# A change to a kernel

A Trainium2 kernel in raw Bass. Each change is traced through the code before it is run; then its result is given, and at the end why.

## The inputs

The reference program's inputs, by name, type and shape:

~~~text
x: float32 [8, 192, 48, 48]
L0_conv_in_proj_w: float32 [768, 192]
L0_conv_conv_w: float32 [384, 1, 3, 3]
L0_conv_conv_b: float32 [384]
L0_conv_x_proj_w: float32 [4, 44, 384]
L0_conv_dt_w: float32 [4, 384, 12]
L0_conv_dt_b: float32 [4, 384]
L0_conv_A_logs: float32 [1536, 16]
L0_conv_Ds: float32 [1536]
L0_conv_ln_w: float32 [384]
L0_conv_ln_b: float32 [384]
L0_conv_out_proj_w: float32 [192, 384]
L1_conv_w_qkv: float32 [576, 192]
L1_conv_b_qkv: float32 [576]
L1_conv_w_dw: float32 [576, 1, 3, 3]
L1_conv_b_dw: float32 [576]
L1_conv_w_proj: float32 [192, 192]
L1_conv_b_proj: float32 [192]
L1_conv_temperature: float32 [4, 1, 1]
~~~

## The kernel

This version passes the check below. Parts that the changes do not touch are left out, as marked.

~~~python
from contextlib import ExitStack
import numpy as np
import concourse.bass as bass
from concourse import mybir
F32 = mybir.dt.float32
BF16 = mybir.dt.bfloat16
ALU = mybir.AluOpType
ACT = mybir.ActivationFunctionType
ds = bass.ds
NB, C, H, W = 8, 192, 48, 48
L = H * W
CP = 96
CT = C // CP
DI = 384
J = DI // 128
K, N, R = 4, 16, 12
CH = 8 * W
NC = L // CH
HP = H + 2
PAD = HP * HP
# ... lines 21 to 45 left out
NP, ND, NT = len(POOL_N), len(DVE_N), 3 * len(TURN_N)
# ... lines 47 to 76 left out
UK = 3
UC = UK * NC
UNIT_AT = (10, 14)
# ... lines 80 to 82 left out
def build(nc, t, out):
    ctx = ExitStack()
    with ctx:
        def sb(name, shape, dt=F32):
            return ctx.enter_context(nc.sbuf_tensor(name, shape, dt))
        def sem(name):
            return ctx.enter_context(nc.semaphore(name))
# ... lines 90 to 122 left out
        xn_d = nc.dram_tensor("x_normed", (NB + 2, CP, CT, L), F32, kind="Internal").ap()
        z_d = nc.dram_tensor("z_raw", (NB + 1, J, 128, L), F32, kind="Internal").ap()
        xi_d = nc.dram_tensor("x_padded", (NB + 1, J, 128, PAD), F32, kind="Internal").ap()
        xz = sb("xz", [CP, CT, CH])
        x_st = sb("x_st", [128, 10, HP])
        z_st = sb("z_st", [128, CH])
        hst = sb("hst", [128, N, J])
        gst = sb("gst", [CP, CT, 6, 6])
        gmv = sb("gmv", [CP, CT, 2])
        gdm = sb("gdm", [CP, CT])
        gd2 = sb("gd2", [CP, CT])
        gq = sb("gq", [CP, CT])
        gmean = sb("gmean", [CP, CT])
        glog = sb("glog", [CP, CT])
        grs = sb("grs", [CP, 2, CT])
        gnb = sb("gnb", [CP, 2, CT])
        area = sb("area", [128, AREA])
        ps = ctx.enter_context(nc.psum_tensor("ps", [128, 8, 512], F32))
        def ar(off, n, p0=0, p1=128):
            return area[p0:p1, off:off + n]
        u_v = ar(U, 2 * J * L).rearrange("p (o j l) -> p o j l", o=2, j=J)
        dts = ar(DTS, L)
        row_b = ar(ROWB, 2 * ROWS * CH).rearrange("p (s r l) -> p s r l", s=2, r=ROWS)
        row_c = ar(ROWC, 2 * ROWS * CH).rearrange("p (s r l) -> p s r l", s=2, r=ROWS)
        stage = ar(STG, 2 * L, 0, 4 * N).rearrange("p (o l) -> p o l", o=2)
        y_v = ar(Y, J * L).rearrange("p (j l) -> p j l", j=J)
        dlt = ar(DEL, 2 * JC).rearrange("p (b j l) -> p b j l", b=2, j=J)
        du = ar(DU, 2 * JC).rearrange("p (b j l) -> p b j l", b=2, j=J)
        dbu = ar(DBU, NH * JC).rearrange("p (b j l) -> p b j l", b=NH, j=J)
        hb = ar(HB, NH * JC).rearrange("p (b j l) -> p b j l", b=NH, j=J)
        ht = ar(HT, JC).rearrange("p (t c) -> p t c", t=3)
        c_t = ar(CT_T, 2 * MT * 32).rearrange("p (t n) -> p t n", n=32)
        xpad_l = [ar(i, PAD) for i in (XPAD, XPAD2)]
        xpads = [v.rearrange("p (h w) -> p h w", h=HP) for v in xpad_l]
        w_qkv = ar(WQ, CT * QT * 128, 0, CP).rearrange("p (t m) -> p t m", t=CT)
        w_pr = ar(WPR, PAIRS * C).rearrange("p (i c) -> p i c", i=PAIRS)
        z_first = ar(XS, J * L).rearrange("p (j l) -> p j l", j=J)
        xf = ar(XF, CT * L, 0, CP).rearrange("p (t l) -> p t l", t=CT)
        x_v = ar(X, CT * L, 0, CP).rearrange("p (t l) -> p t l", t=CT)
        xn1 = ar(XN1, CT * L, 0, CP).rearrange("p (t l) -> p t l", t=CT)
        z_v = ar(Z, J * L).rearrange("p (j l) -> p j l", j=J)
        sq_v = ar(SQ, J * L).rearrange("p (j l) -> p j l", j=J)
        q_v = ar(Q, PAIRS * L).rearrange("p (i l) -> p i l", i=PAIRS)
        kz = ar(KZ, PAIRS * L).rearrange("p (i l) -> p i l", i=PAIRS)
        v_v = ar(V, PAIRS * L).rearrange("p (i l) -> p i l", i=PAIRS)
        vt = ar(VT, PAIRS * MT * 128).rearrange("p (i m c) -> p i m c", i=PAIRS, m=MT)
        xp2 = [ar(XP2 + i * PADS, PAD).rearrange("p (h w) -> p h w", h=HP) for i in range(3)]
        kr = ar(KS, 2 * MT)
        kn = ar(KS + 2 * MT, PAIRS * 2 * MT).rearrange("p (i m) -> p i m", i=PAIRS)
        ksc = ar(KS + 6 * MT, PAIRS * 2 * MT).rearrange("p (i m) -> p i m", i=PAIRS)
        pb = ar(PB, 4 * QC).rearrange("p (b l) -> p b l", b=4)
        sqq = [ar(VT + L, L), ar(XP2, L)]
        sqk = [ar(V, L), ar(XP2 + L, L)]
        sum_rows = ar(SUMS, 128)
        consts = sem("consts")
        prepared = sem("prepared")
        exp_a = sem("exp_a")
        phase = sem("phase")
        passed = sem("passed")
        x_in = sem("x_in")
        stored = sem("stored")
        gn_v = sem("gn_v")
        gn_p = sem("gn_p")
        gn_a = sem("gn_a")
        w_at = sem("w_at")
        xn_out = sem("xn_out")
        xz_in = sem("xz_in")
# ... lines 190 to 195 stand in the diff
        in_mm = sem("in_mm")
        in_ev = sem("in_ev")
        pad0 = sem("pad0")
        conv = sem("conv")
        gel = sem("gel")
        uwh = sem("uwh")
        xp_mm = sem("xp_mm")
        xp_ev = sem("xp_ev")
        xp_dv = sem("xp_dv")
        rows_out = [sem("rows_out0"), sem("rows_out1")]
        b_in = [sem("b_in0"), sem("b_in1")]
        c_in = [sem("c_in0"), sem("c_in1")]
        c_ps = sem("c_ps")
        da = sem("da")
        scan = sem("scan")
        dbus = sem("dbus")
        carry = sem("carry")
        hcs = sem("hcs")
        hcp = sem("hcp")
        ysum = sem("ysum")
        ct_mm = sem("ct_mm")
        ct_cp = sem("ct_cp")
        turn_mm = sem("turn_mm")
        turn_cp = sem("turn_cp")
        turn_sum = sem("turn_sum")
        yev = sem("yev")
        dp_mm = sem("dp_mm")
        dp_rd = sem("dp_rd")
        dp_a = sem("dp_a")
        dp_v = sem("dp_v")
        dp_u = sem("dp_u")
        z_mm = sem("z_mm")
        z_ge = sem("z_ge")
        mu_mm = sem("mu_mm")
        cen = sem("cen")
        sqs = sem("sqs")
        var_mm = sem("var_mm")
        rsd = sem("rsd")
        nrm = sem("nrm")
        gate = sem("gate")
        o_mm = sem("o_mm")
        x1s = sem("x1s")
        qk_mm = sem("qk_mm")
        qk_ev = sem("qk_ev")
        cv2 = sem("cv2")
        kclr = sem("kclr")
        qsq = sem("qsq")
        n_mm = sem("n_mm")
        n_ac = sem("n_ac")
        k_v = sem("k_v")
        k_ac = sem("k_ac")
        qn = sem("qn")
        vt_mm = sem("vt_mm")
        vt_ev = sem("vt_ev")
        s_mm = sem("s_mm")
        ex = sem("ex")
        pv = sem("pv")
        o_ev = sem("o_ev")
        r_mm = sem("r_mm")
        r_ac = sem("r_ac")
        sums_in = sem("sums_in")
        on = sem("on")
        p_mm = sem("p_mm")
        x2s = sem("x2s")
        loads = [
            (w_in[:], t["w_in"]), (w_xp[:], t["w_xp"]), (w_dt[:], t["w_dt"]),
            (ident[:], t["ident"]), (a_neg[:], t["a_logs"]), (d_skip[:], t["ds"]), (w_cv[:], t["w_cv"]),
# ... lines 263 to 281 left out
        def snap(e, v):
            return v if isinstance(v, int) else e.snap(v)
        def conv_taps(e, base, i, done, src, dst, w, bias):
            base = snap(e, base + 18 * i)
            acc = dst.rearrange("p (h w) -> p h w", h=H)
# ... lines 287 to 295 left out
                        e.scalar_tensor_tensor(out=a, in0=x, scalar=w[:, i, tap:tap + 1], in1=a,
                                               op0=ALU.mult, op1=ALU.add).then_inc(done, 1)
        def conv_qkv(e, b, i):
            p, kind = divmod(i, 3)
            e.wait_ge(qk_ev, b * 36 + (6 * i + 6 + 2))
            conv_taps(e, b * 108, i, cv2, xp2[i % 3], (v_v[:, p], q_v[:, p], kz[:, p])[kind], w_dw, b_dw)
        def copy_vt(e, b, p, g):
            n = (min(4 * g + 4, MT) - 4 * g) * 128
            e.wait_ge(vt_mm, b * 10 + (5 * p + g + 1))
            e.activation(vt[:, p, 4 * g:min(4 * g + 4, MT)],
                         ps[:, 3 + g % 2, 0:n].rearrange("p (m c) -> p m c", c=128), ACT.Copy).then_inc(vt_ev, 1)
        def column_copy(e, b, j):
            wait_conv(e, b, J - 1)
            e.wait_ge(gel, b * 3 + (j + 1))
            return u_v[:, 1, j].rearrange("p (w h) -> p w h", w=W), u_v[:, 0, j].rearrange("p (h w) -> p w h", h=H)
        def walk(e, body):
            for k in range(K):
                last, nxt = ((k - 1, NC - 1) if k else None), ((k + 1, 0) if k < K - 1 else None)
                body(k, 0, 0, last, (k, 1))
                with e.Fori(0, 2) as cc:
                    c = e.snap(2 * cc)
                    body(k, c + 1, 1, (k, c), (k, c + 2))
                    body(k, c + 2, 0, (k, c + 1), (k, c + 3))
                body(k, NC - 1, 1, (k, NC - 2), nxt)
        def pos(k, c):
            return c * CH if k < 2 else (NC - 1) * CH - c * CH
        def rev(ap, k):
            return ap if k < 2 else ap[:, ::-1]
        def turn_at(m):
            for t, n in enumerate(TURN_N):
                if n + 1 <= m <= n + 3:
                    return n, 3 * t + m - n - 1, m - n - 1
            return None
        def ct_group(q):
            return q // 3, 8 * (q % 3), (8, 8, 2)[q % 3], (0, 1, 4, 5, 6, 7)[q]
        def y_chunk(k, c):
            if k % 2 == 0:
                return y_v[:, :, ds(pos(k, c), CH)]
            return y_v.rearrange("p j (h w) -> p j w h", h=H)[:, :, ds(c * 8 if k < 2 else (NC - 1) * 8 - c * 8, 8), :]
        def y_psum(k):
            p = ps[:, 5:8, 0:CH]
            return p if k % 2 == 0 else p.rearrange("p j (w h) -> p j w h", w=8)
        @block.sync
        def _(e):
            for dst, src in loads:
                e.dma_start(dst, src).then_inc(consts, 16)
            e.dma_start(xf, t["x"][0:1].rearrange("o (t p) l -> p (o t) l", p=CP)).then_inc(x_in, 16)
            def row_group(g, k, c, q, first, dst, landed):
                alone(e)
                e.dma_start(dst[:, q % 2], rows[k % 2:k % 2 + 1, 2 * N * (k // 2) + first + ROWS * q:
                                               2 * N * (k // 2) + first + ROWS * (q + 1), ds(pos(k, c), CH)]
                            .broadcast_to([128, ROWS, CH])).then_inc(landed[q % 2], 16)
            def b_group(g, k, c, q):
                e.wait_ge(dbus, g * 16 + (ROWS * q + ROWS))
                row_group(g, k, c, q, 0, row_b, b_in)
            def c_group(g, k, c, q):
                before = ROWS * ((q + 2) % 4) + ROWS
                e.wait_ge(hcp, g * NP + (NP * (q // 2) + sum(n < before for n in POOL_N)))
                alone(e)
                e.wait_ge(c_ps, g * ND + (ND * (q // 2) + sum(n < before for n in DVE_N)))
                row_group(g, k, c, q, N, row_c, c_in)
            def store_x(b, k, c):
# ... lines 358 to 370 stand in the diff
                e.dma_start(z_d[ds(b + 1, 1), k:k + 1].rearrange("o j p l -> p (o j l)")[:, ds(c * CH, CH)], z_st[:])\
                    .then_inc(z_out, 16)
            def load_x(b, k, c):
                e.wait_ge(unit_mm, b * 2 * UC + c * 2 + (2 * NC * k + 2))
                alone(e)
                e.dma_start(xz[:], xn_d[ds(b + 1, 1)].rearrange("o p t l -> p (o t) l")[:, :, ds(c * CH, CH)])\
                    .then_inc(xz_in, 16)
            def scan_rows(b):
                e.wait_ge(xn_out, b * 16 + 16)
                alone(e)
                e.wait_ge(xp_dv, b * 12 + 3)
                alone(e)
                e.dma_start(rows[0][:, 0:CH], stage[:, 0, 0:CH]).then_inc(rows_out[0], 16)
                e.wait_ge(rows_out[0], b * 32 + 16)
                alone(e)
                b_group(e.snap(b * 24), 0, 0, 0)
                e.wait_ge(xp_dv, b * 12 + 8)
                alone(e)
                e.dma_start(rows[0][:, CH:L], stage[:, 0, CH:L]).then_inc(rows_out[0], 16)
# ... lines 390 to 399 stand in the diff
                            e.wait_ge(z_out, b * 16 * UC + 16)
                            alone(e)
                            e.dma_start(z_v, z_d[ds(b, 1)].rearrange("o j p l -> p (o j) l")).then_inc(z_in, 16)
                        if q < 3:
                            b_group(g, k, c, q + 1)
                        elif nxt:
                            if not last:
                                e.wait_ge(rows_out[0], b * 32 + 32)
                                alone(e)
                            if nxt[0] != k and nxt[0] == 1:
                                e.wait_ge(rows_out[1], b * 16 + 16)
# ... lines 411 to 418 stand in the diff
                            e.dma_start(rows[1], stage[:, 1]).then_inc(rows_out[1], 16)
                walk(e, body)
            def image(b, nxt):
                scan_rows(b)
                e.wait_ge(phase, b * 8 + 4)
                e.dma_start(x_v, t["x"][ds(b, 1)].rearrange("o (t p) l -> p (o t) l", p=CP)).then_inc(x_in, 16)
                e.dma_start(w_qkv, t["w_qkv"]).then_inc(w_at, 16)
                e.dma_start(w_pr, t["w_pr"]).then_inc(w_at, 16)
                wait_cv2(e, b, QT - 1)
                e.dma_start(xf, t["x"][ds(nxt, 1)].rearrange("o (t p) l -> p (o t) l", p=CP)).then_inc(x_in, 16)
                e.wait_ge(gn_v, b * 2 * GN_OPS + 4 * GN_OPS)
                alone(e)
                e.dma_start(xn_d[ds(b + 2, 1)].rearrange("o p t l -> p (o t) l"), xf).then_inc(xn_out, 16)
                e.wait_ge(xi_out, b * 16 * UC + 16 * UC + 16)
# ... lines 433 to 438 stand in the diff
                        alone(e)
                    e.dma_start(xpad_l[j % 2], xi_d[ds(b + 1, 1), j:j + 1].rearrange("o j p l -> p (o j l)"))\
# ... lines 441 to 446 stand in the diff
            e.wait_ge(gn_v, 2 * GN_OPS)
            e.dma_start(xn_d[1:2].rearrange("o p t l -> p (o t) l"), xf).then_inc(xn_out, 16)
            with e.Fori(0, NB - 2) as b:
                image(b, b + 2)
                alone(e)
            for b in range(NB - 2, NB):
                image(b, NB - 1)
                alone(e)
            e.wait_ge(stored, (NB + 1) * 16)
        @block.tensor
        def _(e):
            e.wait_ge(consts, 16 * len(loads))
            e.wait_ge(prepared, 13)
            def group_sum(n, step):
                e.wait_ge(gn_v, n * GN_OPS + (14 + 4 * step))
                e.matmul(ps[0:CP, 5, 8 * step:8 * step + CT], gmat[:], (gq[:], gmv[:, :, 0])[step == 0],
                         start=True, stop=True).then_inc(gn_p, 1)
            group_sum(0, 0)
            group_sum(0, 1)
            e.wait_ge(gn_v, GN_OPS)
            for j in range(J):
                if j:
                    e.wait_ge(in_ev, 3 * j)
                for q in range(3):
                    for s in range(2):
                        for k in range(CT):
                            m = e.matmul(ps[:, 2 * q + s, 0:CH], w_in[:, k, j * 128:(j + 1) * 128],
                                         xf[:, k, (2 * q + s) * CH:(2 * q + s + 1) * CH], start=k == 0, stop=k == CT - 1)
                    m.then_inc(in_mm, 1)
            e.wait_ge(in_ev, 9)
            for j in range(J):
                for c in range(NC):
                    e.wait_ge(z_ge, 6 * j + c + 1)
                    for k in range(CT):
                        m = e.matmul(ps[:, c, 0:CH], w_in[:, k, DI + j * 128:DI + (j + 1) * 128],
                                     xf[:, k, c * CH:(c + 1) * CH], start=k == 0, stop=k == CT - 1)
                    m.then_inc(z_mm, 1)
            e.wait_ge(z_ge, 24)
            group_sum(1, 0)
            group_sum(1, 1)
            e.wait_ge(gn_v, 2 * GN_OPS)
            def front(b):
                def x_proj(o, c):
                    if c == 0:
                        e.wait_ge(gel if o == 0 else uwh, b * 3 + 3)
                    if o == 0 or c >= 2:
                        e.wait_ge(xp_ev, b * 12 + (6 * o + c + 1))
                        e.wait_ge(xp_dv, b * 12 + (6 * o + c + 1))
                    for j in range(J):
                        m = e.matmul(ps[:, 2 * o + c % 2, 0:CH], w_xp[:, j, o], u_v[:, o, j, c * CH:(c + 1) * CH],
                                     start=j == 0, stop=j == J - 1)
                    m.then_inc(xp_mm, 1)
                def turn_c(o):
                    e.wait_ge(xp_ev, b * 12 + (6 * o + 8))
                    e.wait_ge(xp_dv, b * 12 + (6 * o + 8))
                    if o == 1:
                        e.wait_ge(dp_v, b * 72 + 3)
                    alone(e)
                    for q in range(3 * o, 3 * o + 3):
                        _, t0, n, bank = ct_group(q)
                        for i in range(n):
                            t = t0 + i
# ... lines 509 to 516 left out
                        for j in range(J):
                            e.matmul(ps[:, 5 + j, 0:CH], w_dt[64:128, 0, j * 128:(j + 1) * 128], dts[64:128, 0:CH],
                                     start=True, stop=True).then_inc(dp_mm, 1)
                for c in range(NC):
                    x_proj(1, c)
                    if c == 1:
                        turn_c(0)
                turn_c(1)
            def scan_phase(b):
                def delta_tile(k, c, j, bank=0):
                    e.matmul(ps[:, bank, 0:CH], w_dt[:, k, j * 128:(j + 1) * 128], dts[:, ds(pos(k, c), CH)],
                             start=True, stop=True).then_inc(dp_mm, 1)
                e.wait_ge(ct_cp, b * GM + GM)
                def turn(g, m):
                    n, at, tt = turn_at(m)
                    if tt == 0:
                        e.wait_ge(scan, g * 48 + (3 + 3 * n + 3))
                    e.wait_ge(turn_cp, g * NT + (NT + at))
                    for j in range(J):
                        i = e.matmul(ps[:, 0, j * 128:(j + 1) * 128], hb[:, n % NH, j, tt * 128:(tt + 1) * 128],
                                     ident[:], is_transpose=True)
                    i.then_inc(turn_mm, 1)
                def turned_sum(g, m):
                    n, at, tt = turn_at(m)
                    e.wait_ge(turn_cp, g * NT + (NT + at + 1))
                    for j in range(J):
                        i = e.matmul(ps[:, 5 + j, tt * 128:(tt + 1) * 128], ht[:, tt, j * 128:(j + 1) * 128], ident[:],
                                     start=False, stop=False)
                    i.then_inc(turn_sum, 1)
                def state_sum(g, i):
                    if i in POOL_N:
                        e.wait_ge(hcp, g * NP + (NP + POOL_N.index(i) + 1))
                    else:
                        e.wait_ge(hcs, g * ND + (1 + DVE_N.index(i) + 1))
                    for j in range(J):
                        if i == 0:
                            e.wait_ge(yev, g * 3 + (j + 1))
                        m = e.matmul(ps[:, 5 + j, 0:CH], ident[:], hb[:, i % NH, j], start=i == 0, stop=i == N - 1)
                    m.then_inc(ysum, 1)
                def slot(g, m):
                    for i in SUM_ORDER:
                        if SUM_AT[i] == m and i in POOL_N:
                            state_sum(g, i)
                    if turn_at(m):
                        turn(g, m)
                    if turn_at(m - 1):
                        turned_sum(g, m - 1)
                    for i in SUM_ORDER:
                        if SUM_AT[i] == m and i in DVE_N:
                            state_sum(g, i)
                def unit(k, h, gd, i):
                    e.wait_ge(hcs, gd + (1 + DVE_N.index((8, 12)[i]) + 1))
                    e.wait_ge(xz_in, h * 16 + 16)
                    for t in range(CT):
                        at = i * DI + k * 128
                        m = e.matmul(ps[:, 1, 0:CH], w_in[:, t, at:at + 128], xz[:, t], start=t == 0, stop=t == CT - 1)
                    m.then_inc(unit_mm, 1)
                def body(k, c, par, last, nxt):
                    g = e.snap(b * 24 + (c + k * NC))
                    gd = e.snap(g * ND)
                    h = e.snap(b * UC + (c + k * NC)) if k < UK else None
                    for m in range(N):
                        j = DELTA_AT.get(m) if nxt else None
# ... lines 580 to 590 stand in the diff
                                e.matmul(ps[:, 5 + j, 0:CH], d_diag[:, j], u_v[:, 0, j, ds(pos(k, c), CH)],
                                         start=False, stop=False)
                            else:
                                e.matmul(y_psum(k)[:, j], ident[:], y_chunk(k, c)[:, j], start=False, stop=False)
                walk(e, body)
                g = e.snap(b * 24 + 23)
                slot(g, N)
                slot(g, N + 1)
            def back(b):
                alone(e)
                with e.Fori(0, 3) as cc:
                    for s in range(2):
                        e.wait_ge(cen, b * 6 + cc * 2 + (s + 1))
                        for j in range(J):
                            m = e.matmul(ps[:, 6 + s, 0:CH], mean_m[:], y_v[:, j, ds(cc * 2 * CH + s * CH, CH)],
                                         start=j == 0, stop=j == J - 1)
                        m.then_inc(mu_mm, 1)
                def variance(c):
                    e.wait_ge(sqs, b * 6 + (c + 1))
                    e.wait_ge(nrm, b * 18 + (3 * c + 3))
                    for j in range(J):
                        m = e.matmul(ps[:, c % 2, 0:CH], mean_m[:], sq_v[:, j, c * CH:(c + 1) * CH],
                                     start=j == 0, stop=j == J - 1)
                    m.then_inc(var_mm, 1)
                def out_proj(c):
                    e.wait_ge(gate, b * 18 + (3 * c + 3))
                    for h in range(CT):
                        e.wait_ge(x1s, b * 12 + (2 * c + h + 1))
                        for j in range(J):
                            m = e.matmul(ps[0:CP, 2 + 2 * (c % 2) + h, 0:CH], w_out[:, j, h * CP:(h + 1) * CP],
                                         y_v[:, j, c * CH:(c + 1) * CH], start=j == 0, stop=j == J - 1)
                        m.then_inc(o_mm, 1)
                for c in range(NC):
                    variance(c)
                    if c >= 2:
                        out_proj(c - 2)
                out_proj(NC - 2)
                out_proj(NC - 1)
            def attention(b):
                group_sum(b * 2 + 2, 0)
                group_sum(b * 2 + 2, 1)
                e.wait_ge(gn_v, b * 2 * GN_OPS + 3 * GN_OPS)
                e.wait_ge(w_at, b * 32 + 32)
                alone(e)
                def qkv(i):
                    with e.Fori(0, 3) as cc:
                        for s in range(2):
                            e.wait_ge(qk_ev, b * 36 + cc * 2 + (6 * i + s + 1))
                            for k in range(CT):
                                m = e.matmul(ps[:, 6 + s, 0:CH], w_qkv[:, k, i * 128:(i + 1) * 128],
                                             xn1[:, k, ds(cc * 2 * CH + s * CH, CH)], start=k == 0, stop=k == CT - 1)
                            m.then_inc(qk_mm, 1)
                def transpose_v(p, g):
                    if g >= 2:
                        e.wait_ge(vt_ev, b * 10 + (5 * p + g - 1))
                    for m in range(4 * g, min(4 * g + 4, MT)):
                        i = e.matmul(ps[:, 3 + g % 2, (m % 4) * 128:(m % 4) * 128 + 128],
                                     v_v[:, p, m * 128:(m + 1) * 128], ident[:], is_transpose=True)
                    i.then_inc(vt_mm, 1)
                def q_norm(p, c):
                    if c == 0:
                        e.wait_ge(qsq, b * 4 + 2 * p + 1)
                    if c >= 2:
# ... lines 654 to 746 left out
            with e.Fori(0, NB) as b:
# ... lines 748 to 754 left out
        def _(e):
# ... lines 756 to 772 left out
            for s, v in ((xp_dv, 2), (scan, 3), (hcs, 1), (yev, 3), (cen, 2), (x1s, 4), (x2s, 4), (nrm, 6), (stored, 16), (unit_mm, 2), (xi_out, 16),
# ... lines 774 to 801 left out
            def conv_tiles(b, first=False):
                for j in range(J):
                    if first:
                        e.wait_ge(pad0, 3)
# ... lines 806 to 853 left out
            def scan_phase(b):
                def body(k, c, par, last, nxt):
                    g = e.snap(b * 24 + (c + k * NC))
                    g16, g48, gd = e.snap(g * 16), e.snap(g * 48), e.snap(g * ND)
                    for i in range(N):
# ... lines 859 to 861 left out
                        if free in TURN_N:
                            e.wait_ge(turn_mm, g * NT + ((NT, 0)[before] + 3 * TURN_N.index(free) + 3))
                        else:
                            e.wait_ge(ysum, g * NS + ((NS, 0)[before] + SUM_ORDER.index(free) + 1))
# ... lines 866 to 870 left out
                        if i == 0 and last:
# ... lines 872 to 876 left out
                def times_c(g, i):
                    if i not in DVE_N:
                        return
                    d = DVE_N.index(i)
# ... lines 881 to 883 left out
                    e.tensor_tensor(hb[:, i % NH], hb[:, i % NH], ps[:, 1:2, 0:CH].broadcast_to([128, J, CH]),
# ... lines 885 to 887 left out
            def back(b):
                alone(e)
                with e.Fori(0, 3) as cc:
                    for s in range(2):
                        o = y_v[:, :, ds(cc * 2 * CH + s * CH, CH)]
                        e.wait_ge(mu_mm, b * 6 + cc * 2 + (s + 1))
                        e.tensor_tensor(o, o, ps[:, 6 + s:7 + s, 0:CH].broadcast_to([128, J, CH]),
# ... lines 895 to 981 left out
            with e.Fori(0, NB) as b:
# ... lines 983 to 989 left out
        def _(e):
# ... lines 991 to 1017 left out
            def softplus(g, par, k, op, j, bank=1, h=None):
# ... lines 1019 to 1028 left out
                else:
# ... lines 1030 to 1032 left out
                    if bank == 1 and j == 2:
                        e.wait_ge(hcs, g * ND + (1 + DVE_N.index(8) + 1 - ND))
# ... lines 1035 to 1046 left out
                    e.activation(u_v[:, 0, j], u_v[:, 0, j], ACT.Gelu).then_inc(gel, 1)
                e.preload_act_table_set("natural_log_exp_and_others")
                g0 = e.snap(b * 24)
                e.wait_ge(z_out, b * 16 * UC + 16)
                e.wait_ge(xn_out, b * 16 + 16)
                dt_rows(0, 0)
                dt_rows(0, 1)
                for j in range(J):
                    softplus(g0, 0, 0, "x", j, 5 + j)
                for n, (_, op, j) in enumerate(SOFT):
                    if n % 2 == 0 and n < 8:
                        dt_rows(0, 2 + n // 2)
                    softplus(g0, 0, 0, op, j, 5 + j)
                for c in range(NC):
                    dt_rows(1, c)
            def scan_phase(b):
                def hold_state(k, c, i):
                    src = zeros[:] if isinstance(c, int) and c == NC - 1 else hb[:, i % NH, :, CH - 1 if k < 2 else 0]
                    e.activation(hst[:, i], src, ACT.Copy).then_inc(carry, 1)
                def c_copy(g, i, nxt, h=None):
                    if i not in DVE_N:
                        return
                    if nxt and i == 2:
                        e.wait_ge(dp_rd, g * 3 + (3 + 1))
                    if h is not None and i == 14:
                        e.wait_ge(unit_ev, h * 2 + 2)
                    if nxt and i in (5, 8, 11):
                        e.wait_ge(dp_v, g * 3 + (3 + (i - 2) // 3))
                    d = DVE_N.index(i)
                    q = i // ROWS
                    e.wait_ge(c_in[q % 2], g * 32 + (16 * (q // 2) + 16))
                    e.wait_ge(hcs, g * ND + (d + 1))
                    e.activation(ps[:, 1, 0:CH], row_c[:, q % 2, i % ROWS], ACT.Copy).then_inc(c_ps, 1)
                def turned_product(g, k, c, m):
                    n, at, tt = turn_at(m)
                    t = c * 3 if k < 2 else (NC - 1) * 3 - c * 3
                    e.wait_ge(turn_mm, g * NT + (NT + at + 1))
                    e.wait_ge(turn_sum, g * NT + (NT + at - 2))
                    e.activation(ht[:, tt], ps[:, 0, 0:CH], ACT.Copy,
                                 scale=c_t[:, ds(t + (k % 2 * MT + tt), 1), k // 2 * N + n]).then_inc(turn_cp, 1)
                def unit_out(h, i):
                    e.wait_ge(unit_mm, h * 2 + (2 + i + 1))
                    e.wait_ge(xi_out if i == 0 else z_out, h * 16 + 16)
                    if i == 0:
                        e.activation(x_st[:, 1:9, 1:1 + W], ps[:, 1, 0:CH].rearrange("p (h w) -> p h w", w=W),
                                     ACT.Copy).then_inc(unit_ev, 1)
                    else:
                        e.activation(z_st[:], ps[:, 1, 0:CH], ACT.Copy).then_inc(unit_ev, 1)
                def store_y(g, k, c, j):
                    e.wait_ge(ysum, g * NS + 2 * NS)
                    e.wait_ge(turn_sum, g * NT + 2 * NT)
                    e.activation(y_chunk(k, c)[:, j], y_psum(k)[:, j], ACT.Copy).then_inc(yev, 1)
                e.wait_ge(xp_dv, b * 12 + 14)
                e.wait_ge(ct_cp, b * GM + GM)
                def body(k, c, par, last, nxt):
                    g = e.snap(b * 24 + (c + k * NC))
                    g16, g48 = e.snap(g * 16), e.snap(g * 48)
                    h = e.snap(b * UC + (c + k * NC)) if k < UK else None
                    e.wait_ge(dp_v, g * 3 + 3)
                    for i in range(N):
                        if nxt and i == 3:
                            e.wait_ge(dbus, g16 + 8)
                        for j in range(J):
# ... lines 1110 to 1117 stand in the diff
                                store_y(g - 1, *last, j + 1)
                            if j == 1 and i < 2 and last:
                                turned_product(g - 1, *last, N - 1 + i)
                            elif j == 1 and turn_at(i - 1):
                                turned_product(g, k, c, i - 1)
                        if i == 0 and last:
                            hold_state(*last, N - 1)
# ... lines 1125 to 1130 stand in the diff
                            c_copy(g, i - 1, nxt, h)
                        if i == 2 and last:
                            if k == 0:
                                e.wait_ge(rows_out[0], b * 32 + 32)
                                e.wait_ge(rows_out[1], b * 16 + 16)
                            store_y(g - 1, *last, 0)
                        if nxt:
                            for at, op, j in SOFT:
                                if at == i and op != "ln":
                                    softplus(g + 1, 1 - par, nxt[0], op, j)
                walk(e, body)
                e.wait_ge(scan, b * 1152 + (1152 + 3))
                hold_state(K - 1, NC - 1, N - 1)
                g = e.snap(b * 24 + 23)
                c_copy(g, N - 1, None)
                turned_product(g, K - 1, NC - 1, N - 1)
                turned_product(g, K - 1, NC - 1, N)
                for j in range(J):
                    store_y(g, K - 1, NC - 1, j)
            def back(b):
                alone(e)
                e.preload_act_table_set("gelu_and_others")
                e.wait_ge(z_in, b * 16 + 16)
                for j in range(J):
                    e.activation(z_v[:, j], z_v[:, j], ACT.Gelu).then_inc(z_ge, 1)
                e.preload_act_table_set("natural_log_exp_and_others")
                with e.Fori(0, 3) as cc:
                    for s in range(2):
                        e.wait_ge(cen, b * 6 + cc * 2 + (s + 3))
                        e.activation(sq_v[:, :, ds(cc * 2 * CH + s * CH, CH)], y_v[:, :, ds(cc * 2 * CH + s * CH, CH)],
                                     ACT.Square).then_inc(sqs, 1)
                with e.Fori(0, 3) as cc:
                    for s in range(2):
                        e.wait_ge(var_mm, b * 6 + cc * 2 + (s + 1))
                        e.activation(ps[:, s, 0:CH], ps[:, s, 0:CH], ACT.Ln, bias=eps5[:]).then_inc(rsd, 1)
                        e.wait_ge(rsd, b * 12 + cc * 4 + (2 * s + 1))
                        e.activation(ps[:, s, 0:CH], ps[:, s, 0:CH], ACT.Exp, scale=-0.5).then_inc(rsd, 1)
            def attention(b):
                group_std(b * 2 + 2, 1)
                def pad_qkv(i):
                    if i >= 3:
                        wait_cv2(e, b, i - 3)
                    alone(e)
                    with e.Fori(0, 3) as cc:
                        for s in range(2):
                            e.wait_ge(qk_mm, b * 36 + cc * 2 + (6 * i + s + 1))
                            e.activation(xp2[i % 3][:, ds(cc * 16 + (8 * s + 1), 8), 1:1 + W],
                                         ps[:, 6 + s, 0:CH].rearrange("p (h w) -> p h w", w=W),
                                         ACT.Identity, bias=b_qkv[:, i:i + 1]).then_inc(qk_ev, 1)
                def root(x, y, z, w, done, n):
                    e.activation(y, x, ACT.Relu, bias=ntiny[:]).then_inc(done, 1)
                    e.wait_ge(done, n + 1)
                    e.activation(z, y, ACT.Ln, scale=65536.0, bias=stiny[:]).then_inc(done, 1)
                    e.wait_ge(done, n + 2)
                    e.activation(w, z, ACT.Exp, scale=-0.5, bias=ln_shift[:]).then_inc(done, 1)
                def q_norm(p, c):
                    e.wait_ge(n_mm, b * 14 + (7 * p + c + 1))
                    s = ps[:, c % 2, 0:CH]
                    root(s, s, s, sqq[p][:, c * CH:(c + 1) * CH], n_ac,
                         b * 36 + (18 * p + 3 * c))
                def invert_sums(p, c):
                    s = ps[:, 6 - 4 * p + c % 2, 0:CH]
# ... lines 1193 to 1200 left out
                for p in range(PAIRS):
# ... lines 1202 to 1230 left out
                    with e.Fori(0, 3) as c:
# ... lines 1232 to 1241 left out
                        e.activation(q_v[:, p, ds(c * QC, QC)].rearrange("p (s l) -> p s l", s=2),
# ... lines 1243 to 1245 left out
            with e.Fori(0, NB) as b:
# ... lines 1247 to 1253 left out
        def _(e):
# ... lines 1255 to 1258 left out
            def clear_border(v):
                e.memset(v[..., 0:1, :], 0.0)
                e.memset(v[..., HP - 1:HP, :], 0.0)
                e.memset(v[..., 1:HP - 1, 0:1], 0.0)
                return e.memset(v[..., 1:HP - 1, HP - 1:HP], 0.0)
            for v in xpads:
                clear_border(v).then_inc(pad0, 1)
            e.memset(x_st[:], 0.0).then_inc(pad0, 1)
            def front(b):
# ... lines 1268 to 1270 left out
                e.tensor_tensor(o, u, ones[:, 0:1, None].broadcast_to([128, W, H]), ALU.mult).then_inc(uwh, 1)
            def scan_phase(b):
                def delta_u(g, par, k, c):
                    e.wait_ge(dp_v, g * 3 + 3)
                    e.tensor_tensor(du[:, par], dlt[:, par], u_v[:, k % 2, :, ds(pos(k, c), CH)], ALU.mult)\
# ... lines 1276 to 1279 left out
                def delta_u_b(g, i, par):
                    q = i // ROWS
                    e.wait_ge(b_in[q % 2], g * 32 + (16 * (q // 2) + 16))
                    e.tensor_tensor(dbu[:, i % NH], du[:, par],
                                    row_b[:, q % 2, i % ROWS:i % ROWS + 1].broadcast_to([128, J, CH]),
                                    ALU.mult).then_inc(dbus, 1)
                def times_c(g, i):
# ... lines 1287 to 1290 left out
                    e.tensor_tensor(hb[:, i % NH], hb[:, i % NH],
                                    row_c[:, q % 2, i % ROWS:i % ROWS + 1].broadcast_to([128, J, CH]),
# ... lines 1293 to 1295 left out
                def body(k, c, par, last, nxt):
# ... lines 1297 to 1313 left out
            def attention(b):
# ... lines 1315 to 1318 left out
                e.tensor_tensor(sum_rows.rearrange("p (h c) -> p h c", h=2), ssel[:, :, None].broadcast_to([128, 2, 64]),
                                ones[:, 0:1, None].broadcast_to([128, 2, 64]), ALU.mult).then_inc(sums_in, 1)
            with e.Fori(0, NB) as b:
# ... lines 1322 to 1328 left out
def layouts(i):
# ... lines 1330 to 1363 left out
    return {
        "x": i["x"].reshape(NB, C, L),
# ... lines 1366 to 1369 left out
        "ds": np.transpose(i["L0_conv_Ds"].reshape(K, J, 128), (2, 1, 0)),
# ... lines 1371 to 1379 left out
        "t_all": np.broadcast_to(temp, (128, HEADS)), "hones": hones, "hind": hind, "ssel": ssel,
        "sel": np.tile(np.eye(2 * N, dtype=f), (3, 1)),
    }
def kernel(**inputs):
# ... lines 1384 to 1391 left out
    out = nc.dram_tensor("out", (NB, C, L), F32, kind="ExternalOutput").ap()
    build(nc, t, out)
    r = _run(nc, [arrays], core_ids=[0])
    return r.results[0]["out"].reshape(NB, C, H, W)
~~~

## The check

Each version is built for the chip and then run in the instruction-level simulator with its race detector on. The run must end, and the outputs must be finite and agree with the reference within bounds. A version can fail by a data race, a semaphore race, a deadlock, NaN or inf, wrong values, a read of memory that it has not written, or a refusal by the build. The simulator fills memory that was never written with NaN and refuses most reads of bytes that still belong to an earlier tile.

## Change 1, to the kernel above

~~~diff
--- before.py
+++ after.py
@@ -190,6 +190,7 @@
         unit_mm = sem("unit_mm")
         unit_ev = sem("unit_ev")
         xi_out = sem("xi_out")
+        xi_top = sem("xi_top")
         xi_in = [sem("xi_in0"), sem("xi_in1")]
         z_out = sem("z_out")
         z_in = sem("z_in")
@@ -358,13 +359,9 @@
                 dst = xi_d[ds(b + 1, 1), k:k + 1].rearrange("o j p l -> p (o j l)")
                 e.wait_ge(unit_ev, b * 2 * UC + c * 2 + (2 * NC * k + 1))
                 alone(e)
-                if isinstance(c, int):
-                    r = 0 if c == 0 else 41
-                    e.dma_start(dst[:, r * HP:(r + 9) * HP], x_st[:, r > 0:(r > 0) + 9].rearrange("p h w -> p (h w)"))\
-                        .then_inc(xi_out, 16)
-                else:
-                    e.dma_start(dst[:, ds(c * 8 * HP + HP, 8 * HP)], x_st[:, 1:9].rearrange("p h w -> p (h w)"))\
-                        .then_inc(xi_out, 16)
+                rows8 = 9 if isinstance(c, int) and c == NC - 1 else 8
+                e.dma_start(dst[:, ds(c * 8 * HP + HP, rows8 * HP)], x_st[:, 1:1 + rows8].rearrange("p h w -> p (h w)"))\
+                    .then_inc(xi_out, 16)
             def store_z(b, k, c):
                 e.wait_ge(unit_ev, b * 2 * UC + c * 2 + (2 * NC * k + 2))
                 alone(e)
@@ -390,10 +387,11 @@
                 def body(k, c, par, last, nxt):
                     g = e.snap(b * 24 + (c + k * NC))
                     for q in range(4):
-                        if q == 0 and last and last[0] < UK:
+                        if q == 1 and last and last[0] < UK:
+                            store_x(b, *last)
                             store_z(b, *last)
-                        if q == 3 and k < UK:
-                            store_x(b, k, c)
+                        if q == 1 and k < UK:
+                            load_x(b, k, c)
                         if q == 1 and k == UK and last[0] < UK:
                             e.wait_ge(dp_u, b * 24 + UC)
                             alone(e)
@@ -411,8 +409,6 @@
                                 alone(e)
                             b_group(g + 1, *nxt, 0)
                         c_group(g, k, c, q)
-                        if q == 0 and k < UK:
-                            load_x(b, k, c)
                         if q == 0 and not last:
                             e.wait_ge(xp_dv, b * 12 + 14)
                             alone(e)
@@ -433,6 +429,7 @@
                 alone(e)
                 e.wait_ge(n_mm, b * 14 + 14)
                 alone(e)
+                e.wait_ge(xi_top, 16)
                 for j in range(J):
                     if j == 2:
                         e.wait_ge(conv, b * 54 + (54 + 18))
@@ -441,6 +438,9 @@
                         .then_inc(xi_in[j % 2], 16)
                 e.wait_ge(x2s, b * 12 + 16)
                 e.dma_start(out[ds(b, 1)].rearrange("o (t p) l -> p (o t) l", p=CP), x_v).then_inc(stored, 16)
+            e.wait_ge(pad0, 3)
+            e.dma_start(xi_d[:, :, :, 0:HP].rearrange("n j p l -> p (n j) l"),
+                        x_st[:, 0:1].broadcast_to([128, (NB + 1) * J, HP])).then_inc(xi_top, 16)
             e.wait_ge(z_ge, 6 + 18)
             e.dma_start(z_d[0:1].rearrange("o j p l -> p (o j) l"), z_first).then_inc(z_out, 16)
             e.dma_start(xf, t["x"][1:2].rearrange("o (t p) l -> p (o t) l", p=CP)).then_inc(x_in, 16)
@@ -580,11 +580,11 @@
                         if j is not None:
                             e.wait_ge(hcs, gd + (1, 2, 3)[j])
                             delta_tile(*nxt, j, 1)
+                        if k < UK and m in UNIT_AT:
+                            unit(k, h, gd, UNIT_AT.index(m))
                         if m < 2 and last:
                             slot(g - 1, N + m)
                         slot(g, m)
-                        if k < UK and m in UNIT_AT:
-                            unit(k, h, gd, UNIT_AT.index(m))
                         if m in ADD_AT:
                             j = ADD_AT[m]
                             if k == 0:
@@ -1110,8 +1110,6 @@
                             e.wait_ge(scan, g48 + (3 * i + j + 1))
                             e.activation(ps[:, 2 + j, 0:CH], dlt[:, par, j], ACT.Exp,
                                          scale=a_neg[:, j, k, i:i + 1]).then_inc(da, 1)
-                            if k < UK and j == 0 and i - 1 in UNIT_AT:
-                                unit_out(h, UNIT_AT.index(i - 1))
                             if nxt and j == 0 and i in X_AT:
                                 softplus(g + 1, 1 - par, nxt[0], "x", X_AT[i])
                             if j < 2 and i == 3 and last:
@@ -1125,6 +1123,8 @@
                             c_copy(g - 1, N - 1, None)
                         if i >= 1:
                             hold_state(k, c, i - 1)
+                        if k < UK and i - 1 in UNIT_AT:
+                            unit_out(h, UNIT_AT.index(i - 1))
                         if nxt and i in LN_AT:
                             softplus(g + 1, 1 - par, nxt[0], "ln", LN_AT[i], h=h if i == 11 else None)
                         if i >= 1:
~~~

### Trace

1. Hunks in the diff's order.
 - A semaphore `xi_top` is added.
 - `store_x`: the int and non-int branches merge. It writes `rows8` rows of `x_padded` from row `8c+1`, and no longer writes row 0.
 - `body` on sync: `store_x` moves from q=3 of its own chunk to q=1 of the next. `store_z` of the last chunk moves from q=0 to q=1. `load_x` moves from after `c_group` at q=0 to q=1.
 - `image`: `e.wait_ge(xi_top, 16)` is added before the `xpad_l` loads.
 - Sync prologue: a `pad0` wait and one DMA of `x_st[:, 0:1]`, broadcast, into row 0 of every image and j of `xi_d`.
 - Tensor: `unit` (bank 1) goes ahead of the slots of the same m.
 - Scalar: `unit_out` moves from j=0 of the exp loop to after `hold_state`, before the "ln" step.

2. Does every row of `x_padded` still get written? HP=50, NC=6. Chunk 0 writes rows 1 to 8, chunk 1 rows 9 to 16, chunk 4 rows 33 to 40. Chunk 5 has rows8=9: offset 5·8·50+50=2050, row 41, through row 49, from `x_st[:, 1:10]`. Row 0 is left to the new DMA.

3. Does `isinstance(c, int) and c == NC - 1` see chunk 5 as an int? Stores now receive `last`. In `walk`, the Fori bodies pass `(k, c)` and `(k, c+1)`: chunks 0, 1 on trip 0 and 2, 3 on trip 1, all register values. The closing body passes `(k, NC - 2)`, the int 4, giving rows8=8. Chunk 5 arrives as `(k - 1, NC - 1)`, an int, giving 9. Chunk 0 arrives as a register value and needs no special row, since row 0 is separate. The bottom row is kept.

4. Number of stores per image: k=0 gives 5 (its first body has `last` None), k=1 gives 6, k=2 gives 6, and k=3, c=0 gives 1 for `(2, 5)`, since `last[0] < UK`. Total 18=UC. Later bodies of k=3 have last[0]=3 and store nothing. `e.wait_ge(xi_out, b * 16 * UC + 16 * UC + 16)` is 304 for b=0: the initial 16 plus 18·16=288. It agrees.

5. The new DMA's operands. The destination `n j p l -> p (n j) l` has n step J·128·PAD and j step 128·PAD, so (n j) merges into 27 entries. The shape is [128, 27, 50], equal to the broadcast source. Partition is dim 0 on the SBUF side, and only the source repeats, which the Trainium skill's DMA page permits. With 128 outermost it uses 16 engines, 8·27=216 runs each plus the increment, far below 65,535. Each destination element is named once.

6. Who writes `x_st` row 0 first? `e.memset(x_st[:], 0.0).then_inc(pad0, 1)`, after the two `clear_border(v).then_inc(pad0, 1)`. The printed increments total 3, so `e.wait_ge(pad0, 3)` includes the x_st memset. `unit_out` writes `x_st[:, 1:9, 1:1 + W]`, never row 0, so the DMA's late reads meet no write. Side columns and row 9 stay zero.

7. Do the unordered `xi_top` write and `store_x` writes to DRAM collide? The first covers elements 0 to 49 of each padded plane; stores start at 50. Bytes are disjoint although the strided spans interleave. A comparable pair already exists: `scan_rows` issues `b_group` reading `rows[0][..., 0:CH]`, then writes `rows[0][:, CH:L]` with no wait on that read, so interleaving alone is not reported there.

8. Is the row 0 data ordered before its read? `xi_in` loads come after `e.wait_ge(xi_top, 16)`. There is one DMA with one increment of 16, so the full count means landed, and the constant 16 holds for all images. The waits before it are each followed by `alone(e)`; wait then DMA without `alone` also stands at `x2s`. Closed.

9. Staging buffers, h=0. `unit_out(0)` waits `xi_out` 16, the initial value. `store_x` for h=0 is issued in chunk 1 at q=1, waiting `unit_ev` 1; `store_z` waits 2. For h=1, `unit_out(0)` waits `xi_out` 32, so store 0 has landed before `x_st` is rewritten. For h=17 the wait is 288=16+17·16. `z_st` is guarded alike by `z_out`. Stores of successive chunks cannot be in flight together, so no partial count can stand in for another.

10. Does the later store deadlock `unit_out(0)`? In chunk h it stands at i=11. Sync must reach q=1 first: at q=0 it needs `b_group` 1 and `c_group` 0, which ask for earlier `dbus`, `hcp` and `c_ps` progress. `store_z` needs `unit_ev` 2(h−1)+2, posted at i=15 of the previous chunk. None needs i=11 of this chunk. The B and C groups at q=2 and 3 come later on sync, and nothing earlier in that queue waits for them.

11. `load_x`: for h=0 it waits `unit_mm` 2, the initial value; for h=1 it waits 4=2+2, both units finished reading `xz`. `unit` waits `xz_in` 16h+16. The load is issued at q=1 and needed at m=10. At h=0 the source `xn_d[1]` is covered by `xn_out` in `scan_rows`. At k=3 no load is made. Closed.

12. Bank 1 around the tensor move. `unit` at m=10 waits `hcs` for state 8, so VectorE has finished its read of bank 1. At m=14 it waits for state 12. Neither wait changed. `delta_tile` remains ahead of it. `unit(1)` overwrites what `unit_out(0)` reads: on scalar, unit_out(0) at i=11 precedes the copy for state 12 at i=13, which precedes its `hcs`. That dependency chain keeps the two apart.

13. Could `unit` before `slot(g, 10)` form a cycle? `turned_product(10)`, where present, sits at i=11, j=1 and waits for a turn issued after unit(0). unit(0) needs the state 8 copy at i=9, already passed. At m=14, `turned_product(14)` at i=15 waits behind unit(1), which needs the copy at i=13. The remaining route is VectorE: a scan before its product of state 12 might need a `hb` slot freed by a sum in slot 14. `SUM_AT`, NH and the emission of `times_c` are left out; turns of state n end by m=n+3, earlier than 14 for states up to 10. No printed line makes the cycle.

14. Scalar move. `unit_out(0)` comes after the three exps of i=11; these wait for scan 10, not for `unit_ev`. It still precedes `softplus(..., "ln", ..., h=h if i == 11 else None)`. `unit_out(1)` at i=15 precedes `c_copy(g, 14, nxt, h)`, which waits `unit_ev` 2h+2. Had it followed, the queue would block itself; it does not. `hold_state` reads hb after the j=2 exp has waited `scan` for that state.

15. k=3, c=0, q=1: both stores, then the `dp_u` wait and the `z_v` load from z_d[b]. Stores write z_d[b+1]; `z_out` b·288+16 was met by the previous image. No overlap.

16. Weighing: rows, counts, buffers and bank 1 all close. The riskiest new access is the broadcast write of row 0, closed by `e.wait_ge(xi_top, 16)` and by `pad0` 3. The residual risk is a slot cycle through the unprinted tables. The forecast is that the version passes.

Verdict before the run: it passes the check (chance of passing: 88 in 100).

### Result

The version passed the check. It also gave the right result on a Trainium2 chip.

## Why change 1 passed

A near version produced NaN or inf:

~~~text
NonfiniteError: x_padded has 57600 nan elements, 18%
~~~

From that version to this one:

~~~diff
--- before.py
+++ after.py
@@ -191,4 +191,5 @@
         unit_ev = sem("unit_ev")
         xi_out = sem("xi_out")
+        xi_top = sem("xi_top")
         xi_in = [sem("xi_in0"), sem("xi_in1")]
         z_out = sem("z_out")
@@ -359,11 +360,7 @@
                 e.wait_ge(unit_ev, b * 2 * UC + c * 2 + (2 * NC * k + 1))
                 alone(e)
-                if isinstance(c, int):
-                    r = 0 if c == 0 else 41
-                    e.dma_start(dst[:, r * HP:(r + 9) * HP], x_st[:, r > 0:(r > 0) + 9].rearrange("p h w -> p (h w)"))\
-                        .then_inc(xi_out, 16)
-                else:
-                    e.dma_start(dst[:, ds(c * 8 * HP + HP, 8 * HP)], x_st[:, 1:9].rearrange("p h w -> p (h w)"))\
-                        .then_inc(xi_out, 16)
+                rows8 = 9 if isinstance(c, int) and c == NC - 1 else 8
+                e.dma_start(dst[:, ds(c * 8 * HP + HP, rows8 * HP)], x_st[:, 1:1 + rows8].rearrange("p h w -> p (h w)"))\
+                    .then_inc(xi_out, 16)
             def store_z(b, k, c):
                 e.wait_ge(unit_ev, b * 2 * UC + c * 2 + (2 * NC * k + 2))
@@ -433,4 +430,5 @@
                 e.wait_ge(n_mm, b * 14 + 14)
                 alone(e)
+                e.wait_ge(xi_top, 16)
                 for j in range(J):
                     if j == 2:
@@ -441,4 +439,7 @@
                 e.wait_ge(x2s, b * 12 + 16)
                 e.dma_start(out[ds(b, 1)].rearrange("o (t p) l -> p (o t) l", p=CP), x_v).then_inc(stored, 16)
+            e.wait_ge(pad0, 3)
+            e.dma_start(xi_d[:, :, :, 0:HP].rearrange("n j p l -> p (n j) l"),
+                        x_st[:, 0:1].broadcast_to([128, (NB + 1) * J, HP])).then_inc(xi_top, 16)
             e.wait_ge(z_ge, 6 + 18)
             e.dma_start(z_d[0:1].rearrange("o j p l -> p (o j) l"), z_first).then_inc(z_out, 16)
~~~

The likeliest break is the chunk index that `store_x` receives. The store now runs with `*last`. In `walk`, chunks 0 to 3 of each k then arrive as register values, chunk 4 as the int `NC - 2`, and chunk 5 as the int in `(k - 1, NC - 1)`. The old branch took any int other than 0 for the bottom chunk.

The near version keeps that branch. Chunk 0 takes the `else` and leaves row 0 unwritten. Chunk 4 is an int, so `r = 0 if c == 0 else 41` puts its data at rows 41 to 49, and rows 33 to 40 are never written. That is 9 rows: 9·50·128 = 57600 elements of 128·2500 = 320000, exactly the 18% in the message about `x_padded`.

Here `rows8 = 9 if isinstance(c, int) and c == NC - 1 else 8` tests the value. The offset `c * 8 * HP + HP` serves int and register alike, so chunk 4 lands at rows 33 to 40 and chunk 5 at 41 to 49. Row 0 comes from the zeroed `x_st[:, 0:1]` after `e.wait_ge(pad0, 3)`, and `e.wait_ge(xi_top, 16)` holds the loads until it has landed. The deciding rule is in the code; the full count of 16 meaning landed is from the Trainium skill's DMA page.

The trace in hindsight. The forecast was right. Step 3 decided it, with step 2: it lists which chunks arrive as ints and gives chunk 4 eight rows. It did not say that the old branch would have misplaced chunk 4.

Step 8 overstates: "The waits before it are each followed by `alone(e)`". In `image`, `e.wait_ge(phase, b * 8 + 4)` is followed directly by a `dma_start`. The conclusion stands. Step 15 says the previous image met the `z_out` count. For b=0 there is none, and the count 16 comes from the prologue's `z_first` store; its conclusion stands too.

Step 7 leans on a comparison with `scan_rows` for what the checker reports. Steps 12 and 13 rest on left-out parts (`DVE_N`, `SUM_AT`, `NH`, the order of `times_c`). The simulator pass settles the interleaved spans and the cycle as far as the check goes; the chip run adds only a right result.

To carry over. When a store is moved so that it gets its chunk index from the previous loop body, list for every chunk whether the index is an int or a register value, and check that any `isinstance` branch still writes every row exactly where it belongs.
